# A change to a kernel

A Trainium2 kernel in raw Bass. Each change is traced through the code before it is run; then its result is given, and at the end why.

## The inputs

From the reference program:

~~~python
kernel_name = 'mk_prb_d2_jaxref_r8_c8ced8'
~~~

The reference program's inputs, by name, type and shape:

~~~text
L0_attn_x: float32 [2, 512, 256]
L0_attn_Wq: float32 [256, 128]
L0_attn_Wk: float32 [256, 128]
L0_attn_Wkg1: float32 [256, 16]
L0_attn_Wkg2: float32 [16, 128]
L0_attn_bkg2: float32 [128]
L0_attn_Wv: float32 [256, 256]
L0_attn_Wg: float32 [256, 256]
L0_attn_bg: float32 [256]
L0_attn_Wo: float32 [256, 256]
L0_attn_ln1_w: float32 [256]
L0_attn_ln2_w: float32 [256]
L0_attn_W1: float32 [256, 704]
L0_attn_W3: float32 [256, 704]
L0_attn_W2: float32 [704, 256]
L0_ffn_w_gate_up: float32 [2048, 256]
L0_ffn_w_proj: float32 [256, 1024]
L1_attn_w_qkv: float32 [256, 768]
L1_attn_b_qkv: float32 [768]
L1_attn_w_out: float32 [256, 256]
L1_attn_b_out: float32 [256]
L1_ffn_Wq: float32 [256, 256]
L1_ffn_Wk: float32 [256, 256]
L1_ffn_Wv: float32 [256, 256]
L1_ffn_Wo: float32 [256, 256]
L1_ffn_w_ln1: float32 [256]
L1_ffn_w_ln2: float32 [256]
L1_ffn_Wr: float32 [8, 256]
L1_ffn_Wg: float32 [8, 512, 256]
L1_ffn_Wu: float32 [8, 512, 256]
L1_ffn_Wd: float32 [8, 256, 512]
~~~

## The kernel

This version passes the check below. Parts that the changes do not touch are left out, as marked.

~~~python
import math
import numpy as np
import concourse.bass as bass
from concourse import mybir
from concourse.alu_op_type import AluOpType as ALU
F32 = mybir.dt.float32
F32R = mybir.dt.float32r
BF16 = mybir.dt.bfloat16
I32 = mybir.dt.int32
U32 = mybir.dt.uint32
ACT = mybir.ActivationFunctionType
AX = mybir.AxisListType
P = 128
D = 256
KC = D // P
CH = 512
NC = 2
TPC = CH // P
NT = NC * TPC
H = 16
HD = D // H
KD = 8
FF_STEPS = 8
SW = [128, 128, 128, 128, 96, 96]
SWO = [sum(SW[:i]) for i in range(6)]
SWH = sum(SW)
NE = 8
EI = 512
EPS = 1e-5
EPS_F32 = float(np.finfo(np.float32).eps)
RSQRT_SEED = float(0x5F3759DF)
NEG = -1.0e30
STACK_K = (0, 1, 2, 0, 1, 0)
STACK_Q = (0, 0, 0, 1, 1, 2)
STG = 512
SEGMENTS = [("kg1", 2 * P), ("q", 2 * P), ("k", 2 * P), ("kg2", P), ("v", 2 * D), ("g", 2 * D), ("o", 2 * D),
            ("w1", 2 * SWH), ("w3", 2 * SWH), ("w2", 6 * D), ("qkv1", 2 * 768), ("qkv0", 2 * 768),
            ("wo1", 2 * D), ("wr", 2 * P), ("wo0", 2 * D)]
def jobs():
    out, at = [], 0
    for name, n in SEGMENTS:
        for c in range(0, n, STG):
            m = min(STG, n - c)
            out.append((name, c, m, at + c))
        at += n
    return out
JOBS = jobs()
LAST_JOB = {name: i for i, (name, *_r) in enumerate(JOBS)}
BLOCKS = 2 * NC * CH // P + NE - 1
ROW = D + 2
EW = 3072
NYS = 4
EARLY = 3
XGA = 11
# ... lines 55 to 60 stand in the diff
        self.sem, self.order, self.n = sem, order, 0
    def tick(self, key):
        self.n += 1
        known = self.order.setdefault(key, self.n)
        assert known == self.n, (key, known, self.n)
        return self.sem, 1
    def upto(self, key):
        return self.sem, self.order.get(key, 1)
def build(nc, orders, w_pack, t_pack, c_pack, r_pack, e_pack, vec_pack, bias_pack, blank_pack, x_in, out):
    from contextlib import ExitStack
    ctx = ExitStack()
    with ctx:
        tallies = {}
        def tally(name):
            tallies[name] = Tally(ctx.enter_context(nc.semaphore(name)), orders.setdefault(name, {}))
            return tallies[name]
        def sem(name):
            return ctx.enter_context(nc.semaphore(name))
        cursor = [(nc.sbuf_base + 31) // 32 * 32]
        limit = nc.sbuf_usable_end
        def at(name, shape, dt, offset):
            return nc.alloc_sbuf_tensor_at(name, [P, *shape], dt, offset=offset)
        def size(shape, dt):
            n = math.prod(shape) * (2 if dt == BF16 else 4)
            return (n + 31) // 32 * 32
        def sb(name, shape, dt):
            o = cursor[0]
            cursor[0] = o + size(shape, dt)
            assert cursor[0] <= limit, (name, cursor[0], limit)
            return at(name, shape, dt, o)
        ident = sb("ident", [P], F32)
        rope = sb("rope", [TPC, 8], F32)
        iota8 = sb("iota8", [8], F32)
        one = sb("one", [2], F32)
        maskf = sb("maskf", [P], F32)
        identb = sb("identb", [P], BF16)
        maskb = sb("maskb", [P], BF16)
        vec = sb("vec", [16], F32)
        bias = sb("bias", [1280], F32)
        X = sb("X", [NT, D], F32)
        rows = sb("rows", [NT, ROW], F32)
        XN = rows[:, :, 0:D]
# ... lines 103 to 136 left out
        m1, _ = plan([("w1h", [2, SWH], F32R), ("w1l", [2, SWH], F32R), ("w3h", [2, SWH], F32R),
                      ("w3l", [2, SWH], F32R)], ffw_at)
        qka_at = o
        m2, o = plan([("QT", [NC * CH], F32), ("KT", [NC * CH], F32), ("AT", [NC * CH], F32)], o)
        m3, _ = plan([("w2h", [6, D], F32R), ("w2l", [6, D], F32R)], qka_at)
# ... lines 142 to 158 left out
        qkv_w, _ = plan([("qkv0h", [2 * 768], F32R), ("qkv0l", [2 * 768], F32R), ("qkv1h", [2 * 768], F32R),
                         ("qkv1l", [2 * 768], F32R)], slot_at[1])
        l1, o = plan([("Va0", [NT, H, 17], F32), ("Va1", [NT, H, 17], F32)], region + 32768)
        o = slot_at[0] + 32768
        l1b, o1 = plan([("PTb", [4, 1280], F32), ("lgT", [CH], F32), ("lgs", [TPC, 8], F32),
# ... lines 164 to 168 left out
        l1a, _ = plan([("P3", [2, 3, 4, CH], BF16)], o)
        l1c, o2 = plan([("qkt", [3, CH], F32), ("rr", [2, CH], F32), ("rt", [2, 4, 4, 8], F32), ("P3c", [4, CH], BF16)], mlp_at)
        p3x, _ = plan([("P3x", [2, 4, CH], BF16)], xa_at)
        wo_w, _ = plan([("wo0h", [512], F32R), ("wo0l", [512], F32R), ("wo1h", [512], F32R), ("wo1l", [512], F32R),
                        ("wrh", [256], F32R), ("wrl", [256], F32R)], x1_at)
        pta, o = plan([("PTa", [4, 1280], F32)], mlp_at)
# ... lines 175 to 180 left out
        moe, _ = plan([("wall", [NE * EW], F32)], region + 4608)
        m, _ = plan([("xga", [XGA, ROW], F32)], region + 103424)
# ... lines 183 to 186 left out
        moe.update(m)
        m, o = plan([(f"{n}{i}", [KC, EI], F32R) for i, ns in ((0, ("wh0_", "wh1_", "wl0_", "wl1_")), (1, ("wl1_", "wl0_", "wh0_", "wh1_")))
                     for n in ns] + [("xgc", [BLOCKS - XGA - NT, ROW], F32)], xt_at)
        assert o <= mlp_at
        moe.update(m)
        m, _ = plan([("ys", [NYS, D], F32)], xa_at)
        moe.update(m)
        m, _ = plan([("A3h", [KC, CH], F32R), ("A3l", [KC, CH], F32R)], region + 4608)
        moe.update(m)
        wall = moe["wall"]
        def weight_part(p_, i, half):
            return flat(moe[f"w{p_}{half}_{i % 2}"])
        def rows_bank(i):
            return (3, 1)[i] if i < 2 else 6
        def turned(n):
            if n == 3:
                return moe["A3h"], moe["A3l"], slice(0, CH), 0
            c = branch(n)[1]
            return XTh, XTl, slice(c * CH, (c + 1) * CH), c * TPC
        def block_rows_of(i):
            if i < NT:
                return rows[:, i, :]
            if i < XGA + NT:
                return moe["xga"][:, i - NT, :]
            return moe["xgc"][:, i - XGA - NT, :]
        L1 = {**l1, **p3x, **l1a, **l1b, **l1c, **l1d, **pta}
        CONSTS = 16 * (len(CONST) + 2)
        Wh, Wl = {}, {}
        for n in ("kg1", "q", "k", "v", "g", "kg2", "o"):
            Wh[n], Wl[n] = L0[n + "h"], L0[n + "l"]
        for n in ("w1", "w3", "w2"):
            Wh[n], Wl[n] = L0[n + "h"], L0[n + "l"]
        for n in ("qkv0", "qkv1"):
            Wh[n], Wl[n] = qkv_w[n + "h"], qkv_w[n + "l"]
        for n in ("wo0", "wo1", "wr"):
            Wh[n], Wl[n] = wo_w[n + "h"], wo_w[n + "l"]
        def wv(t, n):
            return flat(t).rearrange("p (k n) -> p k n", n=n)
        banks = [ctx.enter_context(nc.psum_tensor(f"bank{i}", [P, CH], F32)) for i in range(8)]
        pieces = nc.dram_tensor("pieces", [4, 4, 3, P, CH], BF16).ap()
        sorted_rows = nc.dram_tensor("sorted_rows", [BLOCKS * P, ROW], F32).ap()
        s_const = sem("constants_loaded")
# ... lines 229 to 234 stand in the diff
        s_stack = [[sem(f"stack{i}_half{j}_loaded") for j in range(2)] for i in range(2)]
        s_ones = [sem("ones_rows0_placed"), sem("ones_rows1_placed")]
        s_route = sem("routing_constants_loaded")
        s_blank = sem("blank_rows_written")
        s_put = [sem("first_choice_rows_put"), sem("second_choice_rows_put")]
        s_wb = [sem(f"expert_weights{i}_loaded") for i in range(NE)]
        s_xg = [sem(f"sorted_rows{i}_loaded") for i in range(len(XG_PARTS))]
        s_res = [sem(f"block_result{i}_put") for i in range(NYS)]
        s_fill = sem("residual_rows_written")
        dve_chain = tally("dve_chain")
        act_chain = tally("act_chain")
        pool_chain = tally("pool_chain")
        mm = tally("products_done")
        w_high = tally("weights_high")
        w_split = tally("weights_split")
        xn_ready = tally("normed_ready")
        factors = tally("norm_factors")
        xn_pool = tally("normed_by_gpsimd")
        hi = tally("high_parts")
        lo = tally("low_parts")
        proj = tally("projection_copied")
        dproj = tally("projection_taken")
        decay = tally("decay_ready")
        sgl = tally("silu_g_ready")
        t_abs = tally("ternary_abs")
        t_scl = tally("ternary_scale")
        t_sgn = tally("ternary_digits")
        t_over = tally("ternary_difference")
        t_put = tally("ternary_stored")
        ug = tally("gla_update")
        sc = tally("gla_state")
        qs = tally("gla_readout")
        red = tally("gla_reduced")
        ot_copied = tally("gla_out_copied")
        g_sq = tally("group_squares")
        gated = tally("gated_rows")
        sgr = tally("gate_silu")
        hmr = tally("hidden_ready")
        ahr = tally("hidden_high")
        alr = tally("hidden_low")
        sqr = tally("hidden_square")
        accr = tally("square_sum")
# ... lines 277 to 290 left out
        ex = tally("probabilities")
# ... lines 292 to 296 left out
        setup = tally("constants_cast")
# ... lines 298 to 464 left out
        after = {}
# ... lines 466 to 482 left out
        for g in range(N_HEADS + ST_LAG):
# ... lines 484 to 492 left out
            if h_ >= 0:
                ORDER.append(("st", h_))
# ... lines 495 to 503 left out
        last = [x for k in sorted(after) if k >= N_HEADS for x in after[k]]
# ... lines 505 to 525 left out
            return 2 * c + k
        def mlp_banks(s):
            if steps[s][0][0] == "ff":
                return 4, 5, 6
            return (4, 5, 6) if (s - SWS[0]) % 2 == 0 else (2, 3, 6)
        tri, ones_m = L1["route"][:, 0:P], L1["route"][:, P:2 * P]
        carry = L1["route"][:, 2 * P:2 * P + NE * NT]
        block_no = L1["route"][:, 2 * P + NE * NT:2 * P + NE * NT + BLOCKS]
        ln2_row = L1["route"][:, 2 * P + NE * NT + BLOCKS:2 * P + NE * NT + BLOCKS + D]
        def rows_part(i):
            return [i < e for _b, e in XG_PARTS].index(True)
        block = ctx.enter_context(nc.Block())
        def stack(sp, n, half, j):
            h0, h1 = 8 * half, 8 * half + 8
            Q, K = stacks[n % 2]
            for i in (2 * j, 2 * j + 1):
                for dst, blk, part in ((K, 2, STACK_K[i]), (Q, 0, STACK_Q[i])):
                    src = pieces[n, blk + half, part].rearrange("(r h) t -> r h t", h=8)
                    sp.dma_start(dst[i:6 * HD:6, h0:h1, :], src).then_inc(s_stack[n % 2][half], 16)
        @block.sync
        def _(sp):
            sp.dma_start(X[:, 0:TPC, :], x_in[0].rearrange("(t p) d -> p t d", p=P)).then_inc(s_x[0], 16)
            o = 0
            for (name, n), t in zip(CONST, (ident, L0["acc"], L0["selt"], rope, iota8, one, maskf, L0["sq"])):
                src = c_pack[:, o:o + n]
                dst = flat(t)[:, 0:n]
                sp.dma_start(dst, src).then_inc(s_const, 16)
                o += n
            sp.dma_start(vec[:], vec_pack).then_inc(s_const, 16)
            sp.dma_start(bias[:], bias_pack).then_inc(s_const, 16)
            sp.dma_start(X[:, TPC:NT, :], x_in[1].rearrange("(t p) d -> p t d", p=P)).then_inc(s_x[1], 16)
            def load(j):
                if j >= NSTG:
                    sp.wait_ge(*w_split.upto(j - NSTG))
                _n, _c, m, src = JOBS[j]
                sp.dma_start(stg[:, j % NSTG, 0:m], w_pack[:, src:src + m]).then_inc(s_stg[j % NSTG], 16)
            n0 = LAST_JOB["o"] + 1
            for j in range(n0):
                load(j)
            for i, p in enumerate(PIECES):
                if i >= 2:
                    sp.wait_ge(*t_abs.upto((PIECES[i - 2], 1)))
# ... lines 568 to 573 stand in the diff
                load(j)
            sp.wait_ge(*y.upto(SWS[-1]))
            sp.dma_start(L1["route"][:], r_pack).then_inc(s_route, 16)
            def write_pieces(at_):
                sp.wait_ge(*p_l.upto(4 * at_ + 3))
                for pc in range(3):
                    sp.dma_start(pieces[PN[at_], :, pc].rearrange("b p t -> p b t"), part_rows(at_, pc))\
                        .then_inc(s_pw[PN[at_]], 16)
            def ones_rows(slot):
                sp.dma_start(stacks[slot][1][96:99, :, :], L1["ones_row"][0:3, :].unsqueeze(1).broadcast_to([3, H, CH]))\
                    .then_inc(s_ones[slot], 16)
            sp.wait_ge(*ones_set.upto("row"))
            ones_rows(0)
            write_pieces(0)
            sp.wait_ge(s_pw[0], 48)
            for j in range(3):
                stack(sp, 0, 0, j)
            write_pieces(1)
            for j in range(3):
                stack(sp, 0, 1, j)
            write_pieces(2)
            write_pieces(3)
            sp.wait_ge(*mm.upto(("v", N_TILES // 2 - 1)))
            ones_rows(1)
            for j in range(LAST_JOB["qkv0"] + 1, len(JOBS)):
                load(j)
            for it in ORDER:
                if it[0] == "stk":
                    _, n, half, j, g = it
                    sp.wait_ge(*mm.upto(("s", g, 2)))
                    sp.wait_ge(s_pw[n], 48)
                    if n >= 2 and j == 0:
                        sp.wait_ge(*mm.upto(("st", H * (n - 2) + 8 * half + 7, 2)))
                    stack(sp, n, half, j)
            def expert_weights(k):
                if k == 0:
                    sp.wait_ge(*placed.upto("owner"))
                    sp.wait_ge(*mm.upto(("st", 3 * H - 1, 2)))
                elif k == EARLY:
                    sp.wait_ge(*pv.upto(QUADS - 1))
                elif k == NE - EARLY:
                    sp.wait_ge(*mm.upto(("wout", 3, 1)))
# ... lines 616 to 645 left out
        def _(pe):
# ... lines 647 to 712 left out
            def ternary(p, stage):
# ... lines 714 to 718 left out
                if stage == 0:
                    pe.wait_ge(*t_abs.upto((p, 0)))
                    pe.wait_ge(*setup.upto("grp"))
                    last = nc.tensor.matmul(banks[b][:], same_group, ab, start=True, stop=True)
                elif stage == 1:
                    pe.wait_ge(*t_scl.upto(p))
                    nc.tensor.matmul(banks[b][:], identb[:], ab, start=True, stop=False)
                    last = nc.tensor.matmul(banks[b][:], minus_half, scl, start=False, stop=True)
                else:
                    pe.wait_ge(*t_over.upto(p))
                    nc.tensor.matmul(banks[b][:], identb[:], ab, start=True, stop=False)
                    last = nc.tensor.matmul(banks[b][:], identb[:], over, start=False, stop=True)
# ... lines 731 to 822 left out
                    claim(b, v_ready, u // 2)
                last = token(banks[b][:, u % 2 * D:(u % 2 + 1) * D], f"qkv{a}", 768, 512, D, xh, xl, t)
                if u % 2 == 1:
                    last.then_inc(*mm.tick(("v", u // 2)))
            def to_feature(u):
                pe.wait_ge(*(rotated if tile(u)[0] == 0 else qk_act).upto(("qkt", u)))
                b = 4 + u % 2
                claim(b, p_r, u)
                transposes(b, lambda q: L1["qkt"][:, u % 3, q * P:(q + 1) * P]).then_inc(*mm.tick(("qkT", u)))
            S_GROUPS = [(2, (1,)), (1, (0, 2)), (0, (3,))]
            T_GROUPS = [(3, (0,)), (4, (1, 3)), (5, (2,))]
            def scores(g):
                n, h = g // H, g % H
                if h % 8 == 0:
                    pe.wait_ge(s_stack[n % 2][h // 8], 12 * 16 * (n // 2 + 1))
                Q, K = stacks[n % 2]
                for i_, (b, tiles) in enumerate(S_GROUPS):
                    claim(b, mx, (g, i_))
                    o = 0
                    for i in tiles:
                        w = (i + 1) * P
                        nc.tensor.matmul(banks[b][:, o:o + w], Q[0:96, h, i * P:(i + 1) * P], K[0:96, h, 0:w],
                                         start=True, stop=False)
                        last = nc.tensor.matmul(banks[b][:, o + w - P:o + w], identb[:], maskb[:], start=False, stop=True)
                        o += w
                    last.then_inc(*mm.tick(("s", g, i_)))
            def maxima_rows(q):
                pe.wait_ge(*mxp.upto(q))
                claim(7, mT_ready, q)
                bb = banks[7][:].bitcast(BF16)
                for t in range(TPC):
                    last = nc.tensor.transpose(bb[0:12, t * P:(t + 1) * P], L1["mtok"][:, t, :], identb[:])
                last.then_inc(*mm.tick(("mT", q)))
            def scores_t(g):
                n, h = g // H, g % H
                if h == 0:
                    pe.wait_ge(s_ones[n % 2], 16)
                if h % 4 == 0:
                    pe.wait_ge(s_mrow[g // 4 % 2], 48 * (g // 8 + 1))
                Q, K = stacks[n % 2]
                for i_, (b, tiles) in enumerate(T_GROUPS):
                    claim(b, ex, (g, i_))
# ... lines 865 to 873 stand in the diff
            def attend(q, j):
                n = q // 4
                a, c = branch(n)
                if j == 0:
                    if q == 0:
# ... lines 879 to 886 stand in the diff
                    pt = L1["PTa" if q % 2 == 0 else "PTb"]
                    last = nc.tensor.matmul(banks[6][32 * hh:32 * hh + 17, j * P:CH],
                                            L1[f"Va{a}"][:, c * TPC + j, 4 * (q % 4) + hh, :],
                                            pt[:, hh, PT_AT[j]:PT_AT[j] + w], start=j == 0, stop=j == 3,
                                            skip_group_check=True)
                if j == 3:
                    last.then_inc(*pv.tick(q))
            def attend_rows(q):
                pe.wait_ge(*o_sb.upto(q))
                claim(7, tok, ("att", q))
                transposes(7, lambda t: L1["Osb"][:, t * P:(t + 1) * P]).then_inc(*mm.tick(("ott", q)))
            def block_transposes(i):
                pe.wait_ge(s_xg[rows_part(i)], 16)
                claim(rows_bank(i), bxl, i)
                for k in range(KC):
                    last = nc.tensor.transpose(banks[rows_bank(i)][:, k * P:(k + 1) * P], block_rows_of(i)[:, k * P:(k + 1) * P], ident[:])
                last.then_inc(*mm.tick(("bx", i)))
            def block_in(i):
                xh, xl = moe["xh"][:, i % 2], moe["xl"][:, i % 2]
                pe.wait_ge(*bxl.upto(i))
                for half, who in ((0, bgate), (1, bhid)):
                    b = 2 * half + i % 2
                    claim(b, who, i)
                    pe.wait_ge(*wsl.upto((i, half)))
                    wh, wl = (weight_part(p_, i, half).rearrange("p (k n) -> p k n", k=KC) for p_ in "hl")
                    terms = []
                    for k in range(KC):
                        terms += [(xh[:, k], wh[:, k]), (xl[:, k], wh[:, k]), (xh[:, k], wl[:, k])]
                    product(banks[b][:], terms).then_inc(*mm.tick(("gu", i, half)))
            def block_turn(i):
                pe.wait_ge(*bhid.upto(i))
                claim(4, bht, i)
                transposes(4, lambda t: moe["bhm"][:, i % 2, t * P:(t + 1) * P]).then_inc(*mm.tick(("ht", i)))
            def block_out(i):
                pe.wait_ge(*bht.upto(i))
                b = 5 + 2 * (i % 2)
                claim(b, by, i)
                pe.wait_ge(s_wb[min(i, NE - 1)], 16)
                w0 = place_of[i] + 2 * KC * EI
                product(banks[b][:, 0:D], [(moe["hT"][:, i % 2, m * P:(m + 1) * P], wall[:, bass.ds(w0 + m * D, D)])
                                           for m in range(EI // P)])\
                    .then_inc(*mm.tick(("dn", i)))
            for it in order_of("PE"):
# ... lines 930 to 934 left out
                elif op == "rep":
                    if it[1] == 0:
                        pe.wait_ge(*setup.upto("sel"))
# ... lines 938 to 988 left out
                elif op == "st":
# ... lines 990 to 1037 left out
                    nc.tensor.matmul(banks[7][:, 0:NE * NT], ones_m, L1["before"][:], start=False, stop=True,
                                     skip_group_check=True)
# ... lines 1040 to 1053 left out
        def _(act):
# ... lines 1055 to 1132 left out
            def exps(g):
# ... lines 1134 to 1143 left out
                pt = L1["PTa" if q % 2 == 0 else "PTb"]
                for i_, (b, lo_, w) in enumerate(((3, 0, 512), (4, 512, 512), (5, 1024, 256))):
                    act.wait_ge(*mm.upto(("st", g, i_)))
                    nc.scalar.activation(pt[:, g % 4, lo_:lo_ + w], banks[b][:, 0:w], ACT.Exp).then_inc(*ex.tick((g, i_)))
            for it in order_of("ACT"):
# ... lines 1149 to 1158 left out
                elif op == "cast":
                    nc.scalar.copy(identb[:], ident[:]).then_inc(*setup.tick("identb"))
                    nc.scalar.copy(maskb[:], maskf[:]).then_inc(*setup.tick("maskb"))
                    nc.scalar.copy(flat(L0["grp"]), flat(L0["sq"])[:, 0:2 * P]).then_inc(*setup.tick("grp"))
                    nc.scalar.copy(flat(L0["sel"]), flat(L0["acc"])[:, 0:4 * P]).then_inc(*setup.tick("sel"))
# ... lines 1164 to 1232 left out
                elif op == "mxq":
# ... lines 1234 to 1239 left out
                    Q = stacks[q // 4 % 2][0]
                    for p_ in range(3):
                        h0 = q % 4 * 4
                        act.dma_start(Q[96 + p_:97 + p_, h0:h0 + 4, :], L1["mT"][4 * p_:4 * p_ + 4, q % 2, :])\
                            .then_inc(s_mrow[q % 2], 16)
                elif op == "st":
# ... lines 1246 to 1299 left out
        def _(dve):
# ... lines 1301 to 1376 left out
            def gate_rows(c, pr):
                dve.wait_ge(*mm.upto(("g", c, pr)))
                t0 = c * TPC + 2 * pr
                nc.vector.tensor_tensor(XA[:, t0:t0 + 2, :], banks[p_bank(c, 5 + pr)][:].rearrange("p (t d) -> p t d", t=2),
                                        bias[:, 0:D].unsqueeze(1).broadcast_to([P, 2, D]), ALU.add)\
# ... lines 1382 to 1444 left out
            def group_norm(c, stage):
# ... lines 1446 to 1448 left out
                wide = lambda s_: s_.rearrange("p (t h) -> p t h", h=H).unsqueeze(2).broadcast_to([P, TPC, HD, H])
# ... lines 1450 to 1532 left out
            def maxima(g):
                h = g % H
                for i_, (b, tiles) in enumerate([(2, (1,)), (1, (0, 2)), (0, (3,))]):
                    dve.wait_ge(*mm.upto(("s", g, i_)))
# ... lines 1537 to 1541 left out
                    last.then_inc(*mx.tick((g, i_)))
# ... lines 1543 to 1554 left out
            def att_rows(q):
# ... lines 1556 to 1566 left out
                nc.vector.tensor_tensor(dst, v[:, :, :, 0:HD], rc.unsqueeze(3).broadcast_to([P, TPC, 4, HD]), ALU.mult)\
# ... lines 1568 to 1592 left out
            def router_weights(c):
# ... lines 1594 to 1599 left out
                for j in range(2):
                    tell(nc.vector.tensor_tensor(L1["hot"][:, j, :, ts], iota8[:].unsqueeze(2).broadcast_to([P, NE, TPC]),
                                                 L1["choice"][:, ts, j].unsqueeze(1).broadcast_to([P, NE, TPC]), ALU.is_equal))
# ... lines 1603 to 1611 left out
                nc.vector.tensor_tensor(before, upto_, both, ALU.subtract).then_inc(*mixed.tick("before"))
                nc.vector.tensor_copy(rows[:, :, D], L1["share"][:, 0, :]).then_inc(*share_set.tick(0))
            def place_rows():
# ... lines 1615 to 1626 left out
                link(nc.vector.scalar_tensor_tensor(pos, start.unsqueeze(2).broadcast_to([P, NE, NT]), float(P),
# ... lines 1628 to 1634 left out
            def place_owners():
                nb, cum = L1["counts"][:, 1, :], L1["counts"][:, 2, :]
                tell(nc.vector.tensor_tensor(L1["within"][:], cum.unsqueeze(1).broadcast_to([P, BLOCKS, NE]),
                                             block_no.unsqueeze(2).broadcast_to([P, BLOCKS, NE]), ALU.is_le))
# ... lines 1639 to 1642 left out
                link(nc.vector.tensor_tensor(L1["within"][:], L1["within"][:], used.unsqueeze(1).broadcast_to([P, BLOCKS, NE]), ALU.mult))
                tell(nc.vector.tensor_tensor(order, upto_, used, ALU.subtract))
                link(nc.vector.tensor_reduce(L1["places"][:, 0, :], L1["within"][:], AX.X, ALU.add))
                tell(nc.vector.tensor_tensor(L1["by_rank"][:], order.unsqueeze(1).broadcast_to([P, NE, NE]),
                                             iota8[:].unsqueeze(2).broadcast_to([P, NE, NE]), ALU.is_equal))
                link(nc.vector.tensor_scalar(L1["places"][:, 0, :], L1["places"][:, 0, :], float(NE - 1), float(EW), ALU.min, ALU.mult))
                tell(nc.vector.tensor_scalar(L1["places"][:, 1, :], L1["places"][:, 0, :], float((NE - EARLY) * EW), float(-NE * EW),
                                             ALU.is_ge, ALU.mult))
                link(nc.vector.tensor_tensor(L1["by_rank"][:], L1["by_rank"][:], row.unsqueeze(1).broadcast_to([P, NE, NE]), ALU.mult))
# ... lines 1652 to 1679 left out
                    nc.vector.tensor_tensor(hm[:, 1, :], hm[:, 1, :], hm[:, 2, :], ALU.add).then_inc(*dproj.tick(("sp", it[1])))
# ... lines 1681 to 1755 left out
                elif op == "place":
                    place_rows()
                elif op == "owner":
                    place_owners()
                elif op == "gu":
                    i = it[1]
                    dve.wait_ge(*mm.upto(("gu", i, 1)))
                    dve.wait_ge(*bgate.upto(i))
                    if i >= 2:
                        dve.wait_ge(*mm.upto(("ht", i - 2)))
                    nc.vector.tensor_tensor(moe["bhm"][:, i % 2, :], moe["bsg"][:, i % 2, :], banks[2 + i % 2][:], ALU.mult)\
                        .then_inc(*bhid.tick(i))
                elif op == "bx":
                    i = it[1]
                    dve.wait_ge(*bxh.upto(i))
                    if i >= 2:
                        dve.wait_ge(*mm.upto(("gu", i - 2, 1)))
                    nc.vector.tensor_tensor(moe["xl"][:, i % 2], banks[rows_bank(i)][:, 0:D].rearrange("p (k n) -> p k n", k=KC),
                                            moe["xh"][:, i % 2].bitcast(F32), ALU.subtract).then_inc(*bxl.tick(i))
                elif op == "bw":
                    _, i, half = it
                    if half == 0:
                        if i == 0:
                            dve.wait_ge(*placed.upto("owner"))
                        place = dve.value_load(L1["place_i"][0:1, i:i + 1], min_val=0, max_val=(NE - 1) * EW)
                        dve.wait_ge(s_wb[min(i, NE - 1)], 16)
                    dve.wait_ge(*wsh.upto((i, half)))
                    if i == 1 and half == 1:
                        dve.wait_ge(*mm.upto(("wout", 3, 1)))
                    nc.vector.tensor_tensor(weight_part("l", i, half), wall[:, bass.ds(place + half * KC * EI, KC * EI)],
                                            weight_part("h", i, half).bitcast(F32), ALU.subtract).then_inc(*wsl.tick((i, half)))
                elif op == "dn":
                    i = it[1]
                    dve.wait_ge(*mm.upto(("dn", i)))
                    if i >= NYS:
                        dve.wait_ge(s_res[i % NYS], 16 * (i // NYS))
                    nc.vector.tensor_scalar(moe["ys"][:, i % NYS, :], banks[5 + 2 * (i % 2)][:, 0:D],
                                            block_rows_of(i)[:, D:D + 1], None, ALU.mult).then_inc(*by.tick(i))
        @block.gpsimd
        def _(pool):
            def low_job(j):
                name, c, m, _src = JOBS[j]
# ... lines 1798 to 1803 stand in the diff
                h_, l_ = flat(Wh[name])[:, c:c + m], flat(Wl[name])[:, c:c + m]
                src = stg[:, j % NSTG, 0:m]
                nc.gpsimd.tensor_scalar(h_, src, 1.0, 0.0, ALU.mult, ALU.add).then_inc(*pool_chain.tick(pool_chain.n))
                pool.wait_ge(*pool_chain.upto(pool_chain.n - 1))
                nc.gpsimd.tensor_tensor(l_, src, h_.bitcast(F32), ALU.subtract).then_inc(*w_split.tick(j))
            def seg(name):
                for j in range(len(JOBS)):
                    if JOBS[j][0] == name:
                        split_job(j)
            for n in ("kg1", "q", "k", "kg2", "v", "g", "o"):
                seg(n)
            def norm_rows(c):
                r2 = small[:, 1, TPC:2 * TPC]
                pool.wait_ge(*factors.upto(c))
                for t in range(TPC):
                    g = c * TPC + t
                    ins = nc.gpsimd.tensor_scalar(XA[:, g, :], X[:, g, :], mv[:, t, 0:1], r2[:, t:t + 1], ALU.subtract, ALU.mult)
                ins.then_inc(*xn_pool.tick((0, c, "x1")))
            def norm_row(c, t):
                ins = nc.gpsimd.tensor_scalar(XN[:, c * TPC + t, :], X[:, c * TPC + t, :], mv[:, t, 0:1], small[:, 1, t:t + 1],
                                              ALU.subtract, ALU.mult)
                if t == TPC - 1:
                    ins.then_inc(*xn_pool.tick((0, c, "xt")))
            def difference(p):
                i = PIECES.index(p)
                pool.wait_ge(*t_scl.upto(p))
                if i >= 2:
                    pool.wait_ge(*mm.upto(("tern", PIECES[i - 2], 2)))
                nc.gpsimd.tensor_tensor(L0["over"][:, i % 2, :], L0["scl"][:, i % 2, :], L0["ab"][:, i % 4, :], ALU.subtract)\
                    .then_inc(*t_over.tick(p))
            def mlp(s):
                (kind, c), m, n = steps[s]
                M = SW[m] if kind == "sw" else P
                if kind == "sw":
                    pool.wait_ge(*ahr.upto(s))
                    nc.gpsimd.tensor_tensor(al[0:M, s % 3, :], hm[0:M, s % 3, :], ah[0:M, s % 3, :].bitcast(F32),
                                            ALU.subtract).then_inc(*alr.tick(s))
                else:
                    pool.wait_ge(*sqr.upto(s))
                    if m == 0:
                        ins = nc.gpsimd.tensor_scalar(L0["acc"][:, c, :], L0["sq"][:, 0, :], 1.0, 0.0, ALU.mult, ALU.add)
                    else:
# ... lines 1846 to 1857 left out
            def rotate(u):
                pool.wait_ge(*dproj.upto(("qkt", u)))
                qv = L1["qkt"][:, u % 3, :].rearrange("p (b r h) -> p b r h", r=HD, h=8)
                wide = lambda lo_, n_: rope[:, u % TPC, lo_:lo_ + n_].unsqueeze(1).unsqueeze(3).broadcast_to([P, 4, n_, 8])
# ... lines 1862 to 1869 left out
            for it in order_of("POOL"):
                op = it[0]
                if op == "norm" and it[1:] == (1, 1):
                    norm_rows(1)
                elif op == "xn":
                    norm_row(1, it[1])
                elif op == "tern" and it[2] == 1:
                    difference(it[1])
                elif op == "gate":
                    _, c, pr = it
                    pool.wait_ge(*g_sq.upto((c, pr)))
                    pool.wait_ge(*sgl.upto((c, pr)))
                    v = L0["cen"][:, 2 * pr:2 * pr + 2, :]
                    nc.gpsimd.tensor_tensor(v, v, XA[:, c * TPC + 2 * pr:c * TPC + 2 * pr + 2, :], ALU.mult).then_inc(*gated.tick((c, pr)))
                elif op == "read":
                    read_out(it[1])
                elif op == "hm":
                    mlp(it[1])
                elif op == "w":
                    if it[1] in ("w1", "w3", "w2"):
                        low_job([j for j in range(len(JOBS)) if JOBS[j][0] == it[1]][it[2]])
                        continue
                    if it[1] in ("wo0", "wo1", "wr"):
                        pool.wait_ge(*mm.upto(("v", N_TILES // 2 - 1)))
                    else:
                        pool.wait_ge(*mm.upto(("st", 3 * H - 1, 2)))
                    seg(it[1])
                elif op == "qkvw" and it[1] < len(qkv_jobs):
                    split_job(qkv_jobs[it[1]])
                elif op == "xb":
                    c = it[1]
                    pool.wait_ge(*xn_ready.upto((1, c, "xt")))
                    v = X[:, c * TPC:(c + 1) * TPC, :]
                    nc.gpsimd.tensor_tensor(v, v, bias[:, 1024:1280].unsqueeze(1).broadcast_to([P, TPC, D]), ALU.add)\
                        .then_inc(*xbias.tick(c))
                elif op == "ones":
                    pool.wait_ge(*y.upto(SWS[-1]))
                    for a in range(2):
                        nc.gpsimd.memset(L1[f"Va{a}"][:, :, :, HD:HD + 1], 1.0).then_inc(*ones_set.tick("v" if a else "v0"))
                    pool.wait_ge(*ones_set.upto("v"))
                    nc.gpsimd.memset(L1["ones_row"][0:3, :], 1.0).then_inc(*ones_set.tick("row"))
                    nc.gpsimd.iota(rows[:, :, D + 1].bitcast(I32), [[P, NT]], base=0, channel_multiplier=1)\
# ... lines 1912 to 1917 stand in the diff
                    nc.gpsimd.tensor_tensor(part3(u, 2), L1["rr"][:, u % 2, :].rearrange("p (b n) -> p b n", b=4), part3(u, 1),
                                            ALU.subtract).then_inc(*p_l.tick(u))
                elif op == "xm" and it[2] == 0:
                    c = it[1]
                    for pr in range(2):
                        pool.wait_ge(*dproj.upto(("wout", c, pr)))
                    v = X[:, c * TPC:(c + 1) * TPC, :]
                    nc.gpsimd.tensor_tensor(v, v, XA[:, c * TPC:(c + 1) * TPC, :], ALU.add).then_inc(*x_sum.tick(c))
                elif op == "put":
                    j = it[1]
                    pool.wait_ge(*placed.upto("rank"))
                    pool.wait_ge(*share_set.upto(0))
                    pool.wait_ge(s_blank, 16)
                    if j == 1:
                        pool.wait_ge(s_put[0], 16 * NT)
                        nc.gpsimd.tensor_scalar(rows[:, :, D], L1["share"][:, 1, :], 1.0, 0.0, ALU.mult, ALU.add)\
                            .then_inc(*blank_set.tick("share"))
                        pool.wait_ge(*blank_set.upto("share"))
                    for g in range(NT):
                        nc.gpsimd.indirect_dma_start(
                            sorted_rows, bass.IndirectOffsetOnAxis(ap=L1["slot_i"][:, j, g:g + 1], axis=0), rows[:, g, :], None,
                            bounds_check=BLOCKS * P - 1, oob_is_err=True).then_inc(s_put[j], 16)
                elif op == "dn":
                    i = it[1]
                    pool.wait_ge(*by.upto(i))
                    pool.wait_ge(s_xg[rows_part(i)], 16)
                    if i == 0:
                        pool.wait_ge(s_fill, 16 * NC)
                    else:
                        pool.wait_ge(s_res[(i - 1) % NYS], 16 * ((i - 1) // NYS + 1))
                    nc.gpsimd.indirect_dma_start(
                        out.rearrange("c t d -> (c t) d"), bass.IndirectOffsetOnAxis(ap=block_rows_of(i)[:, D + 1:D + 2].bitcast(U32), axis=0),
                        moe["ys"][:, i % NYS, :], None, bounds_check=NT * P - 1, oob_is_err=False, compute_op=ALU.add)\
                        .then_inc(s_res[i % NYS], 16)
def pack_inputs(inp):
    f = {k: np.asarray(v) for k, v in inp.items()}
    def rows(w, n=None):
        K, N = w.shape
        kc = (K + P - 1) // P
        o = np.zeros((kc * P, n or N), w.dtype)
        o[:K, :N] = w
        return o.reshape(kc, P, -1).transpose(1, 0, 2).reshape(P, -1)
# ... lines 1960 to 1963 left out
           "w1": rows(f["L0_attn_W1"]), "w3": rows(f["L0_attn_W3"])}
    w2 = np.zeros((6, P, D), np.float32)
    for i in range(6):
        w2[i, :SW[i]] = f["L0_attn_W2"][SWO[i]:SWO[i] + SW[i]]
    seg["w2"] = w2.transpose(1, 0, 2).reshape(P, -1)
    by_row = lambda w: w.reshape(w.shape[0], 2, 8, HD).transpose(0, 1, 3, 2).reshape(w.shape[0], D)
    by_rows = lambda q, k, v: np.concatenate([by_row(q), by_row(k), v], 1)
    split = lambda w: np.split(w.reshape(w.shape[0], H, 3, HD).transpose(0, 2, 1, 3).reshape(w.shape[0], 3 * D), 3, 1)
    seg["qkv0"] = rows(by_rows(*split(f["L1_attn_w_qkv"])))
    seg["qkv1"] = rows(by_rows(f["L1_ffn_Wq"].T, f["L1_ffn_Wk"].T, f["L1_ffn_Wv"].T))
    seg["wo0"], seg["wo1"] = rows(f["L1_attn_w_out"]), rows(f["L1_ffn_Wo"].T)
    seg["wr"] = rows(f["L1_ffn_Wr"].T, P)
    for name, n in SEGMENTS:
        assert seg[name].shape == (P, n), (name, seg[name].shape)
    w_pack = np.concatenate([seg[n] for n, _ in SEGMENTS], 1)
    gu = f["L0_ffn_w_gate_up"].reshape(8, 2 * P, KC, P).transpose(3, 0, 2, 1).reshape(P, -1)
    pr = f["L0_ffn_w_proj"].reshape(2, P, 2, 4, P).transpose(4, 0, 2, 3, 1).reshape(P, -1)
    t_pack = np.concatenate([gu, pr], 1)
    vec = np.zeros((P, 16), np.float32)
    for i, n in enumerate(("L0_attn_ln1_w", "L0_attn_ln2_w", "L1_ffn_w_ln1", "L1_ffn_w_ln2")):
        vec[:, 2 * i:2 * i + 2] = f[n].reshape(2, P).T
    vec[:, 8] = f["L0_attn_bkg2"]
    e_pack = np.concatenate([np.concatenate([rows(f["L1_ffn_Wg"][e].T), rows(f["L1_ffn_Wu"][e].T), rows(f["L1_ffn_Wd"][e].T)], 1)
                             for e in range(NE)], 0)
    b = np.concatenate([f["L0_attn_bg"].reshape(H, HD).T.reshape(-1),
                        by_rows(*split(f["L1_attn_b_qkv"][None, :]))[0], f["L1_attn_b_out"]])
    return w_pack, t_pack, e_pack, vec, np.ascontiguousarray(np.broadcast_to(b, (P, 1280)))
def constants(ln2):
    ident = np.eye(P, dtype=np.float32)
    r = np.arange(P)
    sel = (r[:, None, None] % 64 == (np.arange(4)[None, :, None] * H + (r // KD)[None, None, :])).astype(np.float32)
    selt = np.zeros((P, 15 * H), np.float32)
    selt[r, 7 * H + r // KD] = 1
    pos = (np.arange(TPC)[None, :] * P + r[:, None]).astype(np.float32)
    inv = (1.0 / np.float32(10000.0) ** (np.arange(0, 4, 2, dtype=np.float32) / 4)).astype(np.float32)
    ang = (pos[:, :, None] * inv).astype(np.float32)
    co, si = np.cos(ang), np.sin(ang)
    rope = np.concatenate([co, co, -si, si], 2).astype(np.float32)
    iota = np.broadcast_to(np.arange(8, dtype=np.float32), (P, 8))
    parts = {"ident": ident, "sel": sel.reshape(P, -1), "selt": selt, "rope": rope.reshape(P, -1), "iota": iota,
             "one": np.ones((P, 2), np.float32), "mask": np.where(r[None, :] > r[:, None], NEG, 0.0),
             "grp": np.concatenate([r[:, None] // 64 == r[None, :] // 64, -0.5 * ident], 1)}
# ... lines 2006 to 2012 stand in the diff
    r_pack = np.concatenate([route[n] for n, _ in ROUTE], 1).astype(np.float32)
    blank = np.zeros((BLOCKS * P, ROW), np.int32)
    blank[:, D + 1] = 2 * NT * P + np.arange(BLOCKS * P)
    return c_pack, r_pack, blank.view(np.float32)
def kernel(**inputs):
    import concourse.bacc as _bacc
    from concourse.bass_utils import run_bass_kernel_spmd as _run
    w_pack, t_pack, e_pack, vec, bias = pack_inputs(inputs)
    c_pack, r_pack, blank = constants(np.asarray(inputs["L1_ffn_w_ln2"]))
    arrays = {"w_pack": w_pack, "t_pack": t_pack, "c_pack": c_pack, "r_pack": r_pack, "e_pack": e_pack, "vec_pack": vec,
              "bias_pack": bias, "blank_pack": blank, "x_in": np.asarray(inputs["L0_attn_x"])}
    arrays = {k: np.ascontiguousarray(v) for k, v in arrays.items()}
    def program(orders):
        nc = _bacc.Bacc("TRN2", target_bir_lowering=False, num_devices=1)
        args = {k: nc.dram_tensor(k, list(v.shape), mybir.dt.from_np(v.dtype), kind="ExternalInput").ap()
                for k, v in arrays.items()}
        o = nc.dram_tensor("out", [NC, CH, D], F32, kind="ExternalOutput").ap()
        build(nc, orders, out=o, **args)
        return nc
    orders = {}
    program(orders)
    nc = program(orders)
    r = _run(nc, [arrays], core_ids=[0])
    return r.results[0]["out"]
~~~

## The check

Each version is built for the chip and then run in the instruction-level simulator with its race detector on. The run must end, and the outputs must be finite and agree with the reference within bounds. A version can fail by a data race, a semaphore race, a deadlock, NaN or inf, wrong values, a read of memory that it has not written, or a refusal by the build. The simulator fills memory that was never written with NaN and refuses most reads of bytes that still belong to an earlier tile.

## Change 1, to the kernel above

~~~diff
--- before.py
+++ after.py
@@ -55,6 +55,7 @@
 XG_PARTS = [(0, NC * CH // P), (NC * CH // P, NC * CH // P + XGA), (NC * CH // P + XGA, BLOCKS)]
 ROUTE = [("tri", P), ("ones", P), ("carry", NE * NT), ("blocks", BLOCKS), ("ln2", D)]
 CENTRE = KC * D
+CAP = 3e38
 CONST = [("ident", P), ("sel", 4 * P), ("selt", 15 * H), ("rope", TPC * 8), ("iota", 8), ("one", 2), ("mask", P), ("grp", 2 * P)]
 class Tally:
     def __init__(self, sem, order):
@@ -229,6 +230,8 @@
         s_x = [sem("x0_loaded"), sem("x1_loaded")]
         s_stg = [sem(f"stage{i}_loaded") for i in range(NSTG)]
         s_centre = sem("centring_loaded")
+        s_cap = sem("caps_loaded")
+        capped = tally("exponentials_masked")
         s_wf = [sem("ternary0_loaded"), sem("ternary1_loaded")]
         s_pw = [sem(f"pieces{n}_written") for n in range(4)]
         s_mrow = [sem("maxima_rows0_placed"), sem("maxima_rows1_placed")]
@@ -568,6 +571,8 @@
                 sp.dma_start(L0["wf"][:, i % 2, :], t_pack[:, p * CH:(p + 1) * CH]).then_inc(s_wf[i % 2], 16)
             sp.wait_ge(*t_abs.upto((PIECES[10], 1)))
             sp.dma_start(L0["wf"][:, 0, :], c_pack[:, o:o + CENTRE]).then_inc(s_centre, 16)
+            sp.wait_ge(*setup.upto("maskb"))
+            sp.dma_start(maskf[:], c_pack[:, o + CENTRE:o + CENTRE + P]).then_inc(s_cap, 16)
             spread = lambda t: t.rearrange("(p b) d -> p (b d)", p=P)
             sp.dma_start(spread(sorted_rows), spread(blank_pack)).then_inc(s_blank, 16)
             for j in range(n0, LAST_JOB["qkv0"] + 1):
@@ -865,9 +870,8 @@
                     o = 0
                     for j in tiles:
                         w = (4 - j) * P
-                        nc.tensor.matmul(banks[b][:, o:o + w], K[0:99, h, j * P:(j + 1) * P], Q[0:99, h, j * P:CH],
-                                         start=True, stop=False)
-                        last = nc.tensor.matmul(banks[b][:, o:o + P], maskb[:], identb[:], start=False, stop=True)
+                        last = nc.tensor.matmul(banks[b][:, o:o + w], K[0:99, h, j * P:(j + 1) * P], Q[0:99, h, j * P:CH],
+                                                start=True, stop=True)
                         o += w
                     last.then_inc(*mm.tick(("st", g, i_)))
             PT_AT = [0, 512, 1024, 896]
@@ -879,8 +883,7 @@
                         pe.wait_ge(*ones_set.upto("v"))
                     for pr in range(2):
                         pe.wait_ge(*v_ready.upto(2 * PN.index(n) + pr))
-                    for i_ in range(3):
-                        pe.wait_ge(*ex.upto((4 * q + 3, i_)))
+                    pe.wait_ge(*capped.upto(4 * q + 3))
                     claim(6, o_sb, q)
                 w = (4 - j) * P
                 for hh in range(4):
@@ -1798,6 +1801,16 @@
                 pool.wait_ge(*w_high.upto(j))
                 h_, l_ = flat(Wh[name])[:, c:c + m], flat(Wl[name])[:, c:c + m]
                 nc.gpsimd.tensor_tensor(l_, stg[:, j % NSTG, 0:m], h_.bitcast(F32), ALU.subtract).then_inc(*w_split.tick(j))
+            def cap_exponentials(g):
+                if g == 0:
+                    pool.wait_ge(s_cap, 16)
+                pt = L1["PTa" if g // 4 % 2 == 0 else "PTb"][:, g % 4, :]
+                pool.wait_ge(*ex.upto((g, 1)))
+                v = pt[:, 0:1024].rearrange("p (b n) -> p b n", b=2)[:, :, 0:P]
+                nc.gpsimd.tensor_tensor(v, v, maskf[:].unsqueeze(1).broadcast_to([P, 2, P]), ALU.min)
+                pool.wait_ge(*ex.upto((g, 2)))
+                v = pt[:, 896:1152].rearrange("p (b n) -> p b n", b=2)
+                nc.gpsimd.tensor_tensor(v, v, maskf[:].unsqueeze(1).broadcast_to([P, 2, P]), ALU.min).then_inc(*capped.tick(g))
             def split_job(j):
                 name, c, m, _src = JOBS[j]
                 pool.wait_ge(s_stg[j % NSTG], 16 * (j // NSTG + 1))
@@ -1912,6 +1925,8 @@
                         .then_inc(*blank_set.tick("tokens"))
                 elif op == "qk" and tile(it[1])[0] == 0:
                     rotate(it[1])
+                elif op == "st":
+                    cap_exponentials(it[1])
                 elif op == "mid":
                     u = it[1]
                     pool.wait_ge(*p_m.upto(u))
@@ -2006,7 +2021,7 @@
     f = np.arange(D)
     centre = np.eye(D) - (f[:, None] % H == f[None, :] % H) / HD
     parts["centre"] = centre.reshape(KC, P, D).transpose(1, 0, 2).reshape(P, -1)
-    c_pack = np.concatenate([parts[n] for n, _ in CONST] + [parts["centre"]], 1).astype(np.float32)
+    c_pack = np.concatenate([parts[n] for n, _ in CONST] + [parts["centre"], np.where(np.arange(P)[:, None] <= np.arange(P), CAP, 0.0)], 1).astype(np.float32)
     route = {"tri": r[:, None] < r[None, :], "ones": np.ones((P, P)),
              "carry": np.broadcast_to(np.arange(NE * NT) % NT > 0, (P, NE * NT)),
              "blocks": np.broadcast_to(np.arange(BLOCKS), (P, BLOCKS)), "ln2": np.broadcast_to(ln2, (P, D))}
~~~

### Trace

1. Hunks in order.
   - `CAP = 3e38`: a Python constant.
   - New semaphore `s_cap` and tally `capped`.
   - SP: after `setup.upto("maskb")`, a DMA rewrites `maskf` from `c_pack[:, o + CENTRE:o + CENTRE + P]`, raising `s_cap` by 16.
   - PE `scores_t`: the mask matmul (`maskb`, `identb`) on banks 3, 4 and 5 goes; the score matmul gets `stop=True`.
   - PE `attend`: three waits on `ex` become one on `capped.upto(4 * q + 3)`.
   - Pool: `cap_exponentials(g)` does two in-place `min` operations on `PTa`/`PTb` against `maskf`.
   - Pool loop: `op == "st"` calls it.
   - Host: `c_pack` gains 128 columns, CAP where row <= column, else 0.

2. Source columns of the new DMA. The CONST loop leaves `o` at the sum of the CONST widths; the centre load reads `o` to `o + 256`, since CENTRE = 2*128. The new slice covers the next 128 columns. The host appends a [128,128] array directly after `parts["centre"]`, and the DRAM shape comes from `v.shape`. Nothing between changes `o` (`load` has its own names). The slice is in bounds and holds the caps.

3. Does the rewrite of `maskf` race its old contents? The old reader printed is `nc.scalar.copy(maskb[:], maskf[:]).then_inc(*setup.tick("maskb"))`. The setup ticks run identb 1, maskb 2, grp 3, sel 4, so SP waits for 2 in the second building pass. That ACT copy consumed the constant loaded by the first DMA. The increment is attached to the ACT instruction, hence fires at its completion. PE `scores` uses `maskb`, a separate buffer, and is untouched. Other readers of `maskf` could only sit in omitted lines; none is printed.
   Can the wait stall SP? SP has already passed `t_abs` for piece 10, and the ternary matmul of stage 0 needs `setup` "grp", a later tick than "maskb". No cycle there.

4. `s_cap`: one DMA, one increment total of 16; Pool waits for 16 at g == 0. The Trainium skill's DMA page says only the full 16 means that all data landed, and the full 16 is awaited. Later g on the same Pool queue inherit that order. No other writer shares the semaphore.

5. Do the views hit exactly the diagonal blocks? T_GROUPS: bank 3 holds j=0, w=512, copied to pt 0:512. Bank 4 holds j=1 (w=384) and then j=3 (w=128), copied to 512:1024, so j=1 is 512:896 and j=3 is 896:1024. Bank 5 holds j=2, w=256, at 1024:1280. PT_AT = [0, 512, 1024, 896] agrees. Diagonal blocks are the first 128 of each: 0:128, 512:640, 1024:1152, 896:1024.
   First `min`: `pt[:, 0:1024]` as two rows of 512, columns 0:128, gives 0:128 and 512:640. Second: 896:1152 as two rows of 128, gives 896:1024 and 1024:1152. All four are covered once, and nothing else.

6. Orientation. The stationary operand is `K[0:99, h, j*P:(j+1)*P]`, so output partitions are keys and columns are queries. Keep key <= query, that is row <= column; the host array says precisely that. The old form used `maskb` as stationary, which transposed row/column `r[None] > r[:, None]` into masking key > query. Same set. A masked entry becomes min(exp, 0) = 0, since an exponential is not negative; a kept entry is about 1 or less against 3e38 and is unchanged.
   Could inf travel on? A future key is not covered by the row maximum, so its exponential may be large, even inf in an extreme case. min(inf, 0) is 0 before PE reads it. Whether an intermediate inf would be flagged depends on the score range, and a score gap above about 88 is needed; printed lines give no such range, so a small doubt remains.

7. PSUM after removal of the mask matmul. Bank 4: tile 1 writes 0:384 with start, tile 3 writes 384:512 with start. The second start clears bits for the bank, not data, as the PSUM page of the Trainium skill states, and neither tile accumulates afterwards. `last` is the final matmul in each bank, so `mm.tick(("st", g, i_))` is still attached to a real completion. Banks are claimed by `ex`, and Pool touches no PSUM.

8. Pool reads after ACT writes. `exps` ticks (g,0), (g,1), (g,2) on one ACT queue in that order, at 3g+1, 3g+2 and 3g+3 if nothing else ticks it. Waiting on (g,1) covers pt 0:1024, needed by the first `min`; (g,2) covers the rest. For g=0: counts 2 and 3; for g=63: 191 and 192. Row `g % 4` and buffer by `g // 4 % 2` match ACT's `q` choice.
   The first `min` has no increment of its own. Does `capped` cover it? The GPSIMD page gives each core its own share in order, and completion needs all eight cores; each core performs its part of the first before its part of the second. The same 16 partitions belong to the same core both times, and the column ranges are disjoint. So completion of the second entails the first, and across g each earlier pair too.

9. PE reads. `attend(q, 0)` waits `capped` of 4q+3: for q=0 the value 4, for q=7 the value 32, for q=15 the value 64. That follows `ex (4q+3, 2)`, hence every `ex` of the quad, so the removed three waits are implied. j=1..3 follow on PE.
   Buffer reuse: ACT writes the same PT buffer at quad q+2. The guard lies in omitted lines 1134 to 1143; a guard on `pv` of q would, through PE's wait on `capped`, also order the Pool write. Expert loads at k == EARLY wait `pv.upto(QUADS - 1)`, which lies behind `capped` 64.

10. Can Pool deadlock? Its `st` arm waits on ACT's `st` of the same g; ACT waits on PE's `st`. PE's attend for q waits on Pool's `st` 4q+3, and the former `ex` wait already required those to precede it in order. The danger is a Pool item placed before some `st` but waiting on a later one. The printed candidate is `("st", 3 * H - 1, 2)` in the "w" arm, reached only by names other than w1, w3, w2, wo0, wo1, wr. The placement and `order_of("POOL")` are left out. That Pool arms filter shared items (`it[2] == 0`, `it[1:] == (1, 1)`) points to one shared list that does carry "st". No printed line shows a cycle.

11. Operand rules: fp32 SBUF in and out, Pool `min`, a broadcast source of [P,2,P]; both shapes agree. Two semaphores are added, no SBUF.

12. Weighing: the riskiest new access is Pool's in-place write of PT before PE reads it, closed by `pe.wait_ge(*capped.upto(4 * q + 3))` and Pool's per-core order. The remaining risk is the unseen Pool ordering and, slightly, an overflowing exponential. The forecast is a pass.

Verdict before the run: it passes the check (chance of passing: 80 in 100).

### Result

The version was refused by the build.

~~~text
AssertionError: tensor_tensor on nc.gpsimd: min with in0 dt.float32, in1 dt.float32 and out dt.float32 has no Pool-engine datapath: with a floating-point out the Pool engine runs only pow, or add, subtract and mult on floating-point inputs (neuron-cc: NCC_IBIR766 "the Pool engine only supports pow/add/subtract/mult for float TensorTensor", or NCC_IXCG966 / NCC_IXCG083 when in0 is a 32- or 64-bit integer); use nc.vector.tensor_tensor
  line 2045, in program: build(nc, orders, out=o, **args)
  line 1797, in build: @block.gpsimd
  line 1929, in _: cap_exponentials(it[1])
  line 1810, in cap_exponentials: nc.gpsimd.tensor_tensor(v, v, maskf[:].unsqueeze(1).broadcast_to([P, 2, P]), ALU.min)
~~~

## Trying a fix

The message says that a Pool `tensor_tensor` with `ALU.min` on float32 inputs and output has no datapath; with a floating-point output Pool runs only pow, or add, subtract and mult on floating-point inputs. Line 1929 calls `cap_exponentials(it[1])`, whose first `tensor_tensor`, line 1810, is refused while the program is built. The second one has the same `ALU.min` and would be refused next. Step 11 accepted that operation. A repair must zero keys after the query and leave the rest, by an operation Pool has: `ALU.mult` with 1.0 where kept and 0.0 elsewhere, so `CAP` becomes 1.0. Moving `min` to Vector, as the message suggests, would need a place in that engine's order and would abandon the Pool pass; Pool already multiplies in place under `gate`.

~~~diff
--- before.py
+++ after.py
@@ -56,5 +56,5 @@
 ROUTE = [("tri", P), ("ones", P), ("carry", NE * NT), ("blocks", BLOCKS), ("ln2", D)]
 CENTRE = KC * D
-CAP = 3e38
+CAP = 1.0
 CONST = [("ident", P), ("sel", 4 * P), ("selt", 15 * H), ("rope", TPC * 8), ("iota", 8), ("one", 2), ("mask", P), ("grp", 2 * P)]
 class Tally:
@@ -1808,8 +1808,8 @@
                 pool.wait_ge(*ex.upto((g, 1)))
                 v = pt[:, 0:1024].rearrange("p (b n) -> p b n", b=2)[:, :, 0:P]
-                nc.gpsimd.tensor_tensor(v, v, maskf[:].unsqueeze(1).broadcast_to([P, 2, P]), ALU.min)
+                nc.gpsimd.tensor_tensor(v, v, maskf[:].unsqueeze(1).broadcast_to([P, 2, P]), ALU.mult)
                 pool.wait_ge(*ex.upto((g, 2)))
                 v = pt[:, 896:1152].rearrange("p (b n) -> p b n", b=2)
-                nc.gpsimd.tensor_tensor(v, v, maskf[:].unsqueeze(1).broadcast_to([P, 2, P]), ALU.min).then_inc(*capped.tick(g))
+                nc.gpsimd.tensor_tensor(v, v, maskf[:].unsqueeze(1).broadcast_to([P, 2, P]), ALU.mult).then_inc(*capped.tick(g))
             def split_job(j):
                 name, c, m, _src = JOBS[j]
~~~

Both operations become multiplications, which the message allows for float32. A kept exponential times 1.0 is unchanged, and a finite masked one times 0.0 is 0. The risk is overflow: a masked score about 88 above its row maximum would make its exponential infinite, and infinity times zero is NaN where `min` gave 0. Likely the scores stay well below that. The unseen Pool order could still hide a deadlock. No count or space changes, and a pass is expected. Chance of passing: 79 in 100.

The patched version passed the check.

The run confirms that Pool accepts `ALU.mult` here and that the outputs stay within bounds; the patched version was not run on a chip. The patch cures the fault and keeps masking on Pool. It gives up the cap's guard against infinity: infinity times 0.0 is NaN. The score range behind "Likely the scores stay well below that" is not printed; this pass shows only that no masked exponential became infinite for the inputs checked.

## Why change 1 failed

The deciding rule comes from the message: the Pool engine has no datapath for a floating-point `min` of two tensors. `PTa`, `PTb` and `maskf` are all planned as `F32`, so the rule applies to both new operations. Before the change nothing asked Pool for it: the mask was added to the scores in PSUM by the matmul of `maskb` and `identb`, ahead of ACT's `Exp`.

On a chip. The build refuses this version, so no program exists and nothing reaches a chip.

The trace in hindsight. Step 11 went wrong: "fp32 SBUF in and out, Pool `min`, a broadcast source of [P,2,P]; both shapes agree." It checked memory, dtype and shape and assumed that the engine supports the ALU operation. The printed Pool code shows `tensor_tensor` on fp32 only with subtract, mult and add, while `ALU.min` appears in a Vector `tensor_scalar`. That contrast marked the pairing as new and worth checking, though it does not state the rule.

Step 2 has a wrong number that played no part in the refusal. `CENTRE = KC * D` is 2 * 256, so the centre load reads `o` to `o + 512`, not `o + 256`. The new slice starts at `o + CENTRE`, directly behind it, so the step's conclusion stands.

Step 8 called the two column ranges disjoint, and they are: of `pt[:, 0:1024]` the first operation writes 0:128 and 512:640, and the second writes 896:1152. Step 6's doubt about an infinite intermediate was not the fault. Its argument that min(inf, 0) is 0 does not carry over to the patched version, which multiplies and so needs finite exponentials. The missing increment on the first instruction, closed in step 8, remains in the patched version, as do the `capped` wait and the Pool order doubted in step 10.

To carry over. When a change adds a floating-point `tensor_tensor` on `nc.gpsimd`, check the ALU operation itself against pow, add, subtract and mult, besides dtype, memory and shape. `ALU.min` on fp32 is refused there.
